# A change to a kernel

A Trainium2 kernel in Tile. Each change is traced through the code before it is run; then its result is given, and at the end why.

## The inputs

From the reference program:

~~~python
kernel_name = 'mk_xattn_ffn_d1_seqx_r4_6fd75a'
~~~

The reference program's inputs, by name, type and shape:

~~~text
x: float32 [1, 2048, 256]
ctx_1024: float32 [1, 1601, 256]
mask_BxS2_bk0: bool [1, 1601]
L0_xattn_ln_x_g: float32 [256]
L0_xattn_ln_x_b: float32 [256]
L0_xattn_ln_l_g: float32 [256]
L0_xattn_ln_l_b: float32 [256]
L0_xattn_q_gamma: float32 [64]
L0_xattn_k_gamma: float32 [64]
L0_xattn_W_q: float32 [256, 256]
L0_xattn_W_kv: float32 [256, 512]
L0_xattn_W_out: float32 [256, 256]
L0_xattn_b_out: float32 [256]
L0_ffn_w1: float32 [1024, 256]
L0_ffn_conv_w: float32 [1024, 1, 3]
L0_ffn_conv_b: float32 [1024]
L0_ffn_w2: float32 [256, 1024]
~~~

## The kernel

This version passes the check below. Lines that stand in the diff are not repeated here, as marked.

~~~python
from contextlib import ExitStack
import concourse.bass as bass
import concourse.tile as tile
from concourse import mybir
from concourse.bass import ts
from concourse.masks import make_identity
from concourse._compat import with_exitstack
F32 = mybir.dt.float32
BF16 = mybir.dt.bfloat16
U8 = mybir.dt.uint8
AF = mybir.ActivationFunctionType
ALU = mybir.AluOpType
AX = mybir.AxisListType
PSUM = bass.MemoryType.PSUM
P = 128
FMAX = 3.4028234663852886e38
MAGIC = 12582912.0
LN_EPS = 1e-5
RMS_EPS = 1e-8
QUANT_EPS = 1e-5
@with_exitstack
def kernel_body(
    ctx: ExitStack,
    tc: tile.TileContext,
    x: bass.AP,
    latent_ctx: bass.AP,
    mask: bass.AP,
    ln_x_g: bass.AP,
    ln_x_b: bass.AP,
    ln_l_g: bass.AP,
    ln_l_b: bass.AP,
    q_gamma: bass.AP,
    k_gamma: bass.AP,
    w_q: bass.AP,
    w_kv: bass.AP,
    w_out: bass.AP,
    b_out: bass.AP,
    w1: bass.AP,
    conv_w: bass.AP,
    conv_b: bass.AP,
    w2: bass.AP,
    out: bass.AP,
):
    nc = tc.nc
    _, NL, D = x.shape
    NX = latent_ctx.shape[1]
    DH = q_gamma.shape[0]
    H = D // DH
    NPAIR = H * DH // P
# ... lines 50 to 79 stand in the diff
    w2T = const.tile([P, NH, D], BF16, name="w2T")
# ... lines 81 to 112 stand in the diff
            groups.append((False, a, n // P, P) if n >= P else (False, a, 1, n))
        order = [0] + list(range(NL // 512, len(groups))) + list(range(1, NL // 512))
        groups = [groups[i] for i in order]
        toks = {}
        def load(i):
            latent, t0, nb, rows = groups[i]
            t = pw.tile([P, 4, D], F32, tag="tok", name="tok", bufs=3)
            if latent:
                nc.sync.dma_start(t, x_t[:, t0 // P : t0 // P + 4, :])
            else:
                nc.sync.dma_start(
                    t[:rows, :nb, :],
                    latent_ctx[0, t0 : t0 + nb * rows, :].rearrange("(b p) d -> p b d", p=rows),
                )
            toks[i] = t
        load(0)
        load(1)
        def column(name, src):
            t = pro.tile([P, ND], F32, name=name)
            nc.scalar.dma_start(t, src.rearrange("(c p) -> p c", p=P))
            return t
        def head_column(name, src):
            t = pro.tile([P, 1], F32, name=name)
            for i in range(P // DH):
                nc.scalar.dma_start(t[i * DH : (i + 1) * DH, :], src.rearrange("(d o) -> d o", o=1))
            return t
        lg, lb = column("lg", ln_l_g), column("lb", ln_l_b)
        wkv_sb = pro.tile([P, ND, 2 * D], F32, name="wkv_sb")
        nc.scalar.dma_start(wkv_sb, w_kv.rearrange("(c p) o -> p c o", p=P))
        wq_sb = pro.tile([P, ND, D], F32, name="wq_sb")
# ... lines 143 to 151 stand in the diff
        if NX % P:
# ... lines 153 to 165 stand in the diff
            st = pw.tile([P, 4, 6], F32, tag="st", name="st")
            mv = pw.tile([P, 4, 2], F32, tag="mv", name="mv")
            rs = pw.tile([P, 4], F32, tag="rs", name="rs")
# ... lines 169 to 183 stand in the diff
        feats = {}
        def to_features(i):
            latent, _, nb, rows = groups[i]
            g, b_ = (lg, lb) if latent else (xg, xb)
# ... lines 188 to 239 stand in the diff
                        kv[:rows, b, :], feat[:, c, c0 + b * rows : c0 + (b + 1) * rows],
# ... lines 241 to 300 stand in the diff
        for i in range(n):
# ... lines 302 to 407 stand in the diff
                for c in range(ND):
# ... lines 409 to 466 stand in the diff
            for a in range(NH):
                nc.tensor.transpose(tp[:, ts(a, P)], wi[:, a, ts(c, P)], ident16)
            nc.scalar.copy(w1T[:, c, :], tp)
        def transpose_w2(box, hf):
            wi = box["wi"].rearrange("p (a d) -> p a d", a=ND)
            tp = bank("tw2", [P, NH // 2, D], BF16)
            for i in range(NH // 2):
                for a in range(ND):
                    nc.tensor.transpose(
# ... lines 476 to 521 stand in the diff
        box = {}
        def hidden(c):
            ph = ps_h.tile([P, 2, 512], F32, tag="ph", name="ph")
            for j in range(2):
                for k in range(ND):
                    nc.tensor.matmul(
                        ph[:, j, : G + 2], w1T[:, k, ts(c + j, P)], xq_all[:, k, t0 : t0 + G + 2],
                        start=(k == 0), stop=(k == ND - 1),
                    )
            h = fp.tile([P, 2, G + 2], F32, tag="h", name="h", bufs=3)
            nc.vector.tensor_tensor(
                h, ph[:, :, : G + 2],
                ib_all[:, t0 : t0 + G + 2].unsqueeze(1).to_broadcast([P, 2, G + 2]), ALU.mult,
            )
            side = fp.tile([P, 2, G], F32, tag="side", name="side", bufs=3)
            for j in range(2):
                nc.scalar.activation(
                    t[:, c + j, :], h[:, j, 1 : G + 1], AF.Identity,
                    bias=cb_sb[:, c + j : c + j + 1], scale=cw_sb[:, c + j, 1:2],
                )
                nc.scalar.activation(
                    side[:, j, :], h[:, j, 0:G], AF.Copy, scale=cw_sb[:, c + j, 0:1]
                )
                nc.vector.scalar_tensor_tensor(
                    t[:, c + j, :], h[:, j, 2 : G + 2], cw_sb[:, c + j, 2:3], t[:, c + j, :],
                    ALU.mult, ALU.add,
                )
            nc.gpsimd.tensor_tensor(side, side, t[:, c : c + 2, :], ALU.add)
            nc.scalar.activation(t[:, c : c + 2, :], side, AF.Silu)
        def absmax():
            ac = fp.tile([P, G], F32, tag="ac", name="ac")
            nc.vector.tensor_reduce(
                ac, t.rearrange("p c t -> p t c"), AX.X, ALU.max, apply_absolute_value=True
            )
            tp = ps_f.tile([P, QPG, P], F32, tag="small", name="tpa")
            for i in range(QPG):
# ... lines 558 to 564 stand in the diff
            nc.scalar.copy(box["sb"], tb.rearrange("p i t -> p (i t)"))
        def rounding(c):
            half = t[:, ts(c, NH // 2), :]
            eng = nc.gpsimd if c == 0 else nc.vector
            eng.tensor_tensor(
                half, half, box["sb"].unsqueeze(1).to_broadcast([P, NH // 2, G]), ALU.mult
            )
            if "hq" not in box:
                box["hq"] = fp.tile([P, NH, G], BF16, tag="hq", name="hq")
            nc.vector.tensor_scalar(
                box["hq"][:, ts(c, NH // 2), :], half, MAGIC, -MAGIC, ALU.add, ALU.add
            )
        def product(i):
            qb = g * QPG + i
            py = ps_f.tile([P, D], F32, tag="py", name="py")
            for c in range(NH):
                nc.tensor.matmul(
                    py, box["hq"][:, c, ts(i, P)], w2T[:, c, :], start=(c == 0), stop=(c == NH - 1)
# ... lines 583 to 589 stand in the diff
        return first, [absmax, lambda: (rounding(1), rounding(0)), lambda: (product(0), product(1))]
    rest = []
    for g in range(NG):
        first, new = feed_forward(g)
        first[0]()
        for k, step in enumerate(first[1:]):
            if rest:
                rest.pop(0)()
            step()
        rest = new
    for step in rest:
        step()
_INS = [
    'x', 'ctx_1024', 'mask_BxS2_bk0',
    'L0_xattn_ln_x_g', 'L0_xattn_ln_x_b', 'L0_xattn_ln_l_g', 'L0_xattn_ln_l_b',
    'L0_xattn_q_gamma', 'L0_xattn_k_gamma', 'L0_xattn_W_q', 'L0_xattn_W_kv', 'L0_xattn_W_out',
    'L0_xattn_b_out', 'L0_ffn_w1', 'L0_ffn_conv_w', 'L0_ffn_conv_b', 'L0_ffn_w2',
]
_OUTS = [((1, 2048, 256), 'float32')]
def kernel(**inputs):
    import numpy as _np
    import concourse.bacc as _bacc
    import concourse.tile as _tile
    from concourse import mybir as _mybir
    from concourse.bass_utils import run_bass_kernel_spmd as _run
    nc = _bacc.Bacc("TRN2", target_bir_lowering=False, num_devices=1)
    arrays, args = {}, []
    for name in _INS:
        a = _np.ascontiguousarray(inputs[name])
        arrays[f"in_{name}_dram"] = a
        args.append(nc.dram_tensor(f"in_{name}_dram", a.shape, _mybir.dt.from_np(a.dtype), kind="ExternalInput").ap())
    for i, (shape, dtype) in enumerate(_OUTS):
        dt = _mybir.dt.from_np(_np.dtype(dtype))
        args.append(nc.dram_tensor(f"out_{i}_dram", shape, dt, kind="ExternalOutput").ap())
    with _tile.TileContext(nc) as tc:
        kernel_body(tc, *args)
    r = _run(nc, [arrays], core_ids=[0])
    got = tuple(r.results[0][f"out_{i}_dram"] for i in range(len(_OUTS)))
    return got[0]
~~~

## The check

Each version is built for the chip and then run in the instruction-level simulator with its race detector on. The run must end, and the outputs must be finite and agree with the reference within bounds. A version can fail by a data race, a semaphore race, a deadlock, NaN or inf, wrong values, a read of memory that it has not written, or a refusal by the build. The simulator fills memory that was never written with NaN and refuses most reads of bytes that still belong to an earlier tile. Tile gives a tile its slot at its first write; tiles of one tag take their slots in the order in which the code first writes them, while other ready work may be reordered; a deadlock over slots is found when the kernel is built.

## Change 1, to the kernel above

~~~diff
--- before.py
+++ after.py
@@ -50,30 +50,39 @@
     ND = D // P
     HID = w1.shape[0]
     NH = HID // P
-    NK = NX + NL
     NQB = NL // P
     G = 256
     QPG = G // P
     NG = NL // G
+    QW = 512
+    NU = NL // QW
+    NSUB = QW // P
+    assert QW == 512 and NSUB * D == NPAIR * QW
     assert D == 256 and NPAIR == 2 and NL % 512 == 0
     x_t = x.rearrange("o (n p) d -> p (o n) d", p=P)
     out_t = out.rearrange("o (n p) d -> p (o n) d", p=P)
-    xblocks = [(i * P, min(P, NX - i * P)) for i in range((NX + P - 1) // P)]
-    kblocks = xblocks + [(NX + i * P, P) for i in range(NL // P)]
+    NCB = (NX + P - 1) // P
+    NLB = NL // P
+    NKB = NCB + NLB
+    NK = NKB * P
     const = ctx.enter_context(tc.tile_pool(name="const", bufs=1))
+    sm = ctx.enter_context(tc.tile_pool(name="sm", bufs=4))
     ident = const.tile([P, P], F32, name="ident")
     make_identity(nc, ident)
     ident16 = const.tile([P, P], BF16, name="ident16")
     nc.vector.tensor_copy(ident16, ident)
     ones = const.tile([P, P], F32, name="ones")
     nc.gpsimd.memset(ones, 1.0)
-    neg_half = const.tile([P, 4], F32, name="neg_half")
-    nc.gpsimd.memset(neg_half, -0.5)
-    pos_half = const.tile([P, 2 * H], F32, name="pos_half")
-    nc.gpsimd.memset(pos_half, 0.5)
-    maskc = const.tile([P, len(xblocks)], F32, name="maskc")
     ones16 = const.tile([P, P], BF16, name="ones16")
     nc.vector.memset(ones16, 1.0)
+    neg_half = const.tile([P, 2 * H], F32, name="neg_half")
+    nc.gpsimd.memset(neg_half, -0.5)
+    def inverse_root(x, floor, op, rows, shape):
+        nc.gpsimd.tensor_scalar(x, x, floor, None, op)
+        e = neg_half[:rows, : shape[-1]] if len(shape) == 1 else neg_half[
+            :rows, : shape[0] * shape[1]
+        ].rearrange("p (a b) -> p a b", a=shape[0])
+        nc.gpsimd.tensor_tensor(x, x, e, ALU.pow)
     wo_sb = const.tile([P, ND, D], F32, name="wo_sb")
     bo_sb = const.tile([P, D], F32, name="bo_sb")
     w1T = const.tile([P, ND, HID], BF16, name="w1T")
@@ -81,32 +90,64 @@
     cw_sb = const.tile([P, NH, 3], F32, name="cw_sb")
     cb_sb = const.tile([P, NH], F32, name="cb_sb")
     w_mean = const.tile([P, 2], F32, name="w_mean")
+    maskc = const.tile([P, NCB], F32, name="maskc")
     xq_all = const.tile([P, ND, NL + 2], BF16, name="xq_all")
-    ib_all = const.tile([P, NL + 2], F32, name="ib_all")
-    x1_all = const.tile([P, NQB, D], F32, name="x1_all")
+    units1 = const.tile([P, NQB], F32, name="units1")
     for edge in (0, NL + 1):
         nc.gpsimd.memset(xq_all[:, :, edge : edge + 1], 0.0)
-        nc.gpsimd.memset(ib_all[:, edge : edge + 1], 0.0)
-    def rsqrt_eps(dst, var, n, rows=P):
-        nc.gpsimd.tensor_scalar(dst, var, LN_EPS, None, ALU.add)
-        nc.gpsimd.tensor_tensor(dst, dst, neg_half[:rows, :n], ALU.pow)
-    sm = ctx.enter_context(tc.tile_pool(name="sm", bufs=4))
+    q_un = [const.tile([P, NPAIR * QW], F32, name=f"q_un{g}") for g in range(NU)]
+    qT = [t.rearrange("p (j q) -> p j q", j=NPAIR) for t in q_un]
+    x1 = [q_un[qb // NSUB].rearrange("p (s d) -> p s d", d=D)[:, qb % NSUB, :] for qb in range(NQB)]
+    NC = QW // 32
+    sel = const.tile([P, NC], F32, name="sel")
+    nc.vector.tensor_copy(sel, ident[:, 0:NC])
+    for base in (32, 80, 112):
+        nc.vector.tensor_tensor(sel, sel, ident[:, base : base + NC], ALU.add)
+    second = const.tile([P, 1], F32, name="second")
+    nc.vector.memset(second, 0.0)
+    for base in (32, 96):
+        nc.vector.memset(second[base : base + 32, :], -1.0)
     att = ExitStack()
     keys = att.enter_context(tc.tile_pool(name="keys", bufs=1))
     kT = keys.tile([P, NPAIR, NK], F32, name="kT")
-    qT = keys.tile([P, NPAIR, NL], F32, name="qT")
-    v_sb = keys.tile([P, len(kblocks), D], F32, name="v_sb")
-    maskb = keys.tile([P, NX], F32, name="maskb")
-    wts = att.enter_context(tc.tile_pool(name="wts", bufs=1))
-    w1_sb = wts.tile([P, NH, D], F32, name="w1_sb")
-    w2_sb = wts.tile([P, ND, HID], F32, name="w2_sb")
-    with tc.tile_pool(name="pro", bufs=1) as pro, tc.tile_pool(
-        name="pw", bufs=2
-    ) as pw, tc.tile_pool(name="ps_kv", bufs=2, space=PSUM) as ps_kv, tc.tile_pool(
-        name="ps_p", bufs=4, space=PSUM
-    ) as ps_p:
-        def bank(name, shape, dtype=F32):
-            return ps_p.tile(shape, dtype, tag="bank", name=name)
+    v_sb = keys.tile([P, NKB, D], F32, name="v_sb")
+    if NX % P:
+        nc.gpsimd.memset(kT[:, :, NX : NCB * P], 0.0)
+        nc.gpsimd.memset(v_sb[:, NCB - 1, :], 0.0)
+    ring = att.enter_context(tc.tile_pool(name="ring", bufs=NCB + 1))
+    mxp = att.enter_context(tc.tile_pool(name="mxp", bufs=2))
+    ps_b = att.enter_context(tc.tile_pool(name="ps_b", bufs=3, space=PSUM))
+    ps_o = att.enter_context(tc.tile_pool(name="ps_o", bufs=1, space=PSUM))
+    ps_1 = att.enter_context(tc.tile_pool(name="ps_1", bufs=1, space=PSUM))
+    def big(name):
+        return ps_b.tile([P, 2, 512], F32, tag="big", name=name)
+    def bank(name, shape, dtype=F32):
+        return ps_1.tile(shape, dtype, tag="bank", name=name)
+    def halves(hh):
+        return slice(hh * DH, (hh + 1) * DH)
+    units = [(g, pr) for g in range(NU) for pr in range(NPAIR)]
+    mxs, staged = {}, {}
+    def raw_scores(u, j, st, start=True):
+        g, pr = units[u]
+        for hh in range(2):
+            nc.tensor.matmul(
+                st[:, hh, :], kT[halves(hh), pr, ts(j, P)], qT[g][halves(hh), pr, :],
+                start=start, stop=True,
+            )
+    def look_ahead(u, j):
+        if u not in mxs:
+            mxs[u] = mxp.tile([P, 2, NC, NKB], F32, tag="mxs", name="mxs")
+        st = big("sa")
+        raw_scores(u, j, st)
+        if j < NCB:
+            sg = ring.tile([P, 2, QW], F32, tag="sg", name="sg")
+            nc.scalar.activation(sg, st, AF.Identity, bias=maskc[:, j : j + 1])
+            staged[u, j] = st = sg
+        nc.vector.tensor_reduce(
+            mxs[u][:, :, :, j], st.rearrange("p h (c i) -> p h c i", i=32), AX.X, ALU.max,
+            apply_transpose=True,
+        )
+    with tc.tile_pool(name="pro", bufs=1) as pro, tc.tile_pool(name="pw", bufs=2) as pw:
         groups = [(True, a, 4, P) for a in range(0, NL, 512)]
         for a in range(0, NX, 512):
             n = min(512, NX - a)
@@ -143,9 +184,7 @@
         nc.scalar.dma_start(wq_sb, w_q.rearrange("(c p) o -> p c o", p=P))
         kg, qg = head_column("kg", k_gamma), head_column("qg", q_gamma)
         xg, xb = column("xg", ln_x_g), column("xb", ln_x_b)
-        mask8 = pro.tile([P, NX], U8, name="mask8")
-        nc.scalar.dma_start(mask8, mask.to_broadcast([P, NX]))
-        mask8c = pro.tile([P, len(xblocks)], U8, name="mask8c")
+        mask8c = pro.tile([P, NCB], U8, name="mask8c")
         nc.gpsimd.memset(mask8c, 0)
         full = NX // P
         nc.scalar.dma_start(mask8c[:, :full], mask[0, : full * P].rearrange("(j p) -> p j", p=P))
@@ -153,13 +192,10 @@
             nc.scalar.dma_start(
                 mask8c[: NX % P, full : full + 1], mask[0, full * P :].rearrange("(p o) -> p o", o=1)
             )
-        nc.sync.dma_start(w1_sb, w1.rearrange("(a p) d -> p a d", p=P))
-        nc.sync.dma_start(w2_sb, w2.rearrange("(a p) d -> p a d", p=P))
         nc.sync.dma_start(wo_sb, w_out.rearrange("(c p) o -> p c o", p=P))
         nc.sync.dma_start(bo_sb, b_out.rearrange("(o d) -> o d", o=1).to_broadcast([P, D]))
         nc.sync.dma_start(cw_sb, conv_w.rearrange("(c p) o k -> p c (o k)", p=P))
         nc.sync.dma_start(cb_sb, conv_b.rearrange("(c p) -> p c", p=P))
-        nc.vector.tensor_scalar(qg, qg, DH ** -0.5, None, ALU.mult)
         def normalize(i):
             latent, _, nb, rows = groups[i]
             t = toks[i]
@@ -169,15 +205,15 @@
             for b in range(nb):
                 nc.vector.bn_stats(st[:rows, b, :], t[:rows, b, :])
                 nc.vector.bn_aggr(mv[:rows, b, :], st[:rows, b, :])
-            rsqrt_eps(rs[:rows, :nb], mv[:rows, :nb, 1], nb, rows)
+            r, v = rs[:rows, :nb], mv[:rows, :nb, 1]
             if latent:
-                r2 = pw.tile([P, 4], F32, tag="r2", name="r2")
-                nc.gpsimd.tensor_tensor(r2, rs, rs, ALU.mult)
-                nc.gpsimd.tensor_tensor(r2, r2, mv[:, :, 1], ALU.mult)
-                rsqrt_eps(r2, r2, 4)
-                nc.gpsimd.tensor_tensor(rs, rs, r2, ALU.mult)
+                nc.vector.tensor_scalar(r, v, 1.0 + LN_EPS, None, ALU.mult)
+                inverse_root(r, LN_EPS * LN_EPS, ALU.add, rows, (nb,))
+            else:
+                nc.vector.tensor_copy(r, v)
+                inverse_root(r, LN_EPS, ALU.add, rows, (nb,))
             for b in range(nb):
-                nc.gpsimd.tensor_scalar(
+                nc.vector.tensor_scalar(
                     t[:rows, b, :], t[:rows, b, :], mv[:rows, b, 0:1], rs[:rows, b : b + 1],
                     ALU.subtract, ALU.mult,
                 )
@@ -188,52 +224,50 @@
             n = nb * rows
             t = toks.pop(i)
             feats[i] = pw.tile([P, ND, 512], F32, tag="feat", name="feat")
+            tp = big("tp")
             for c in range(ND):
-                tp = bank("tp", [P, 512])
                 for b in range(nb):
                     nc.tensor.transpose(
-                        tp[:, b * rows : (b + 1) * rows], t[:rows, b, ts(c, P)], ident[:rows, :rows]
+                        tp[:, c, b * rows : (b + 1) * rows], t[:rows, b, ts(c, P)],
+                        ident[:rows, :rows],
                     )
                 nc.scalar.activation(
-                    feats[i][:, c, :n], tp[:, :n], AF.Identity,
+                    feats[i][:, c, :n], tp[:, c, :n], AF.Identity,
                     bias=b_[:, c : c + 1], scale=g[:, c : c + 1],
                 )
-        def inverse_rms(src, nb, rows):
+        later = []
+        def head_norm(src, nb, rows, gamma, dst, then):
+            raw = pw.tile([P, 2, D], F32, tag="raw", name="raw", bufs=4)
             sq = pw.tile([P, 2, D], F32, tag="sq", name="sq")
-            ss = pw.tile([P, 2, H], F32, tag="ss", name="ss", bufs=3)
+            ss = pw.tile([P, 2, H], F32, tag="ss", name="ss", bufs=4)
             nc.scalar.activation(sq[:rows, :nb, :], src, AF.Square, scale=DH ** -0.5)
+            nc.scalar.copy(raw[:rows, :nb, :], src)
             nc.vector.tensor_reduce(
                 ss[:rows, :nb, :], sq[:rows, :nb, :].rearrange("p b (h d) -> p b h d", d=DH),
                 AX.X, ALU.add,
             )
-            s = ss[:rows, :nb, :].rearrange("p b h -> p (b h)")
-            nc.gpsimd.tensor_tensor(s, s, pos_half[:rows, : nb * H], ALU.pow)
-            nc.vector.tensor_scalar(s, s, RMS_EPS, None, ALU.max)
-            nc.vector.reciprocal(s, s)
-            return ss
-        later = []
-        def head_norm(src, nb, rows, gamma, dst, col, done=None):
-            ss = inverse_rms(src, nb, rows)
+            s = ss[:rows, :nb, :]
+            inverse_root(s, RMS_EPS * RMS_EPS, ALU.max, rows, (nb, H))
             def finish():
-                nn = pw.tile([P, 2, H, DH], F32, tag="nn", name="nn")
+                nn = pw.tile([P, 2, D], F32, tag="nn", name="nn")
                 nc.vector.tensor_tensor(
-                    nn[:rows, :nb], src.rearrange("p b (h d) -> p b h d", d=DH),
-                    ss[:rows, :nb, :].unsqueeze(3).to_broadcast([rows, nb, H, DH]), ALU.mult,
-                )
-                tp = bank("tph", [P, NPAIR, 2 * P])
+                    nn[:rows, :nb, :].rearrange("p b (h d) -> p b h d", d=DH),
+                    raw[:rows, :nb, :].rearrange("p b (h d) -> p b h d", d=DH),
+                    s.unsqueeze(3).to_broadcast([rows, nb, H, DH]), ALU.mult,
+                )
+                tp = ps_o.tile([P, NPAIR, 2 * P], F32, tag="ot", name="tph")
                 for b in range(nb):
-                    nf = nn[:rows, b].rearrange("p h d -> p (h d)")
                     for j in range(NPAIR):
                         nc.tensor.transpose(
-                            tp[:, j, b * rows : (b + 1) * rows], nf[:, ts(j, P)], ident[:rows, :rows]
+                            tp[:, j, b * rows : (b + 1) * rows], nn[:rows, b, ts(j, P)],
+                            ident[:rows, :rows],
                         )
-                n = nb * rows
-                nc.scalar.activation(
-                    dst[:, :, col : col + n], tp[:, :, :n], AF.Copy, scale=gamma
-                )
+                nc.scalar.activation(dst, tp[:, :, : nb * rows], AF.Copy, scale=gamma)
+                then()
             later.append(finish)
+        ready = []
         def project_kv(j, nb, rows, feat, c0):
-            kv = ps_kv.tile([P, 2, 2 * D], F32, tag="kv", name="kv")
+            kv = big("kv")
             for b in range(nb):
                 for c in range(ND):
                     nc.tensor.matmul(
@@ -241,60 +275,64 @@
                         wkv_sb[:, c, :], start=(c == 0), stop=(c == ND - 1),
                     )
             nc.scalar.copy(v_sb[:rows, j : j + nb, :], kv[:rows, :nb, D:])
-            head_norm(kv[:rows, :nb, :D], nb, rows, kg, kT, kblocks[j][0])
+            head_norm(
+                kv[:rows, :nb, :D], nb, rows, kg, kT[:, :, j * P : j * P + nb * rows],
+                lambda: ready.extend(range(j, j + nb)),
+            )
         def project_q(qb, feat, c0):
-            qp = ps_kv.tile([P, 2, 2 * D], F32, tag="kv", name="qp")
+            qp = bank("qp", [P, 2, D])
             for b in range(2):
                 for c in range(ND):
                     nc.tensor.matmul(
-                        qp[:, b, :D], feat[:, c, c0 + b * P : c0 + (b + 1) * P], wq_sb[:, c, :],
+                        qp[:, b, :], feat[:, c, c0 + b * P : c0 + (b + 1) * P], wq_sb[:, c, :],
                         start=(c == 0), stop=(c == ND - 1),
                     )
-            head_norm(qp[:, :, :D], 2, P, qg, qT, qb * P)
+            g, s = divmod(qb, NSUB)
+            head_norm(qp, 2, P, qg, qT[g][:, :, s * P : (s + 2) * P], lambda: None)
         def parts(i):
             latent, t0, nb, rows = groups[i]
             feat = feats.pop(i)
+            if latent:
+                for b in range(0, nb, 2):
+                    yield lambda b=b: project_q(t0 // P + b, feat, b * P)
             for b in range(0, nb, 2):
                 n = min(2, nb - b)
-                j = t0 // P + b + (len(xblocks) if latent else 0)
+                j = t0 // P + b + (NCB if latent else 0)
                 yield lambda j=j, n=n, b=b: project_kv(j, n, rows, feat, b * P)
-                if latent:
-                    yield lambda b=b: project_q(t0 // P + b, feat, b * P)
         normalize(0)
+        nc.vector.tensor_scalar(qg, qg, DH ** -0.5, None, ALU.mult)
         to_features(0)
         normalize(1)
-        nc.vector.tensor_scalar(maskb, mask8, FMAX, -FMAX, ALU.mult, ALU.add)
         nc.vector.tensor_scalar(maskc, mask8c, FMAX, -FMAX, ALU.mult, ALU.add)
         for i in range(len(groups)):
             if i + 2 < len(groups):
                 load(i + 2)
             for n, part in enumerate(parts(i)):
                 part()
-                if len(later) > 1:
-                    later.pop(0)()
                 if n == 0 and i + 1 < len(groups):
                     to_features(i + 1)
                     if i + 2 < len(groups):
                         normalize(i + 2)
-        while later:
-            later.pop(0)()
-    QW = 512
-    NU = NL // QW
-    NSUB = QW // P
+                if len(later) > 2:
+                    later.pop(0)()
+                for _ in range(min(2, len(ready))):
+                    look_ahead(0, ready.pop(0))
+        while later or ready:
+            if later:
+                later.pop(0)()
+            if ready:
+                look_ahead(0, ready.pop(0))
     tasks = []
     def run_tasks(n):
         for _ in range(min(n, len(tasks))):
             tasks.pop(0)()
-    def quant_scales(amax, i, n):
+    def quant_scales(amax, i, n, unit):
         nc.vector.tensor_scalar(amax, amax, QUANT_EPS, None, ALU.max)
         sc = sm.tile([P, QPG], F32, tag="qsc", name="qsc")
         nc.vector.reciprocal(sc[:, :n], amax)
         nc.vector.tensor_scalar(sc[:, :n], sc[:, :n], 127.0, None, ALU.mult)
-        unit = sm.tile([P, QPG], F32, tag="unit", name="unit", bufs=6)
-        nc.vector.tensor_scalar(
-            unit[:, :n], amax, w_mean[:, i : i + 1], 1.0 / 127.0, ALU.mult, ALU.mult
-        )
-        return sc, unit
+        nc.vector.tensor_scalar(unit, amax, w_mean[:, i : i + 1], 1.0 / 127.0, ALU.mult, ALU.mult)
+        return sc
     def broadcast_rows(tp, cols):
         n = cols.shape[1]
         cm = sm.tile([P, QPG, P], F32, tag="cm", name="cm", bufs=2)
@@ -302,106 +340,83 @@
             nc.gpsimd.tensor_scalar(cm[:, i, :], ones, cols[:, i : i + 1], None, ALU.mult)
             nc.tensor.transpose(tp[:, i, :], cm[:, i, :], ident)
     with att:
-        wk = att.enter_context(tc.tile_pool(name="wk", bufs=2))
+        wk = att.enter_context(tc.tile_pool(name="wk", bufs=1))
         ptp = att.enter_context(tc.tile_pool(name="ptp", bufs=4))
         acp = att.enter_context(tc.tile_pool(name="acp", bufs=2))
-        ps_t = att.enter_context(tc.tile_pool(name="ps_t", bufs=2, space=PSUM))
-        ps_o = att.enter_context(tc.tile_pool(name="ps_o", bufs=1, space=PSUM))
-        ps_1 = att.enter_context(tc.tile_pool(name="ps_1", bufs=3, space=PSUM))
-        def bank(name, shape, dtype=F32):
-            return ps_1.tile(shape, dtype, tag="bank", name=name)
-        spans = [(a, min(512, NX - a), True) for a in range(0, NX, 512)]
-        spans += [(NX + a, 512, False) for a in range(0, NL, 512)]
-        units = [(g, pr) for g in range(NU) for pr in range(NPAIR)]
-        def halves(hh):
-            return slice(hh * DH, (hh + 1) * DH)
-        packs = [keys.tile([P, NSUB, 2, DH], BF16, name=f"pack{i}") for i in range(2)]
-        for pk in packs:
-            nc.vector.memset(pk, 0.0)
-        def max_steps(u):
-            g, pr = units[u]
-            pk = packs[u % 2]
-            for sub in range(NSUB):
-                qb = g * NSUB + sub
-                mx = sm.tile([P, 2, len(spans)], F32, tag="mx", name="mx")
-                for i, (k0, n, masked) in enumerate(spans):
-                    scs = [bank(f"sc{hh}", [P, 512]) for hh in range(2)]
-                    for hh in range(2):
-                        nc.tensor.matmul(
-                            scs[hh][:, :n], qT[halves(hh), pr, ts(qb, P)],
-                            kT[halves(hh), pr, k0 : k0 + n], start=True, stop=True,
-                        )
-                    for hh in range(2):
-                        if masked:
-                            junk = wk.tile([P, 512], F32, tag="junk", name="junk")
-                            nc.vector.tensor_tensor_reduce(
-                                out=junk[:, :n], in0=scs[hh][:, :n], in1=maskb[:, k0 : k0 + n],
-                                scale=1.0, scalar=-FMAX, op0=ALU.add, op1=ALU.max,
-                                accum_out=mx[:, hh, i : i + 1],
-                            )
-                        else:
-                            nc.vector.tensor_reduce(
-                                mx[:, hh, i : i + 1], scs[hh][:, :n], AX.X, ALU.max
-                            )
-                    if i == len(spans) - 1:
-                        nm = sm.tile([P, 2], F32, tag="nm", name="nm")
-                        nc.vector.tensor_reduce(nm, mx, AX.X, ALU.max, negate=True)
-                        nc.vector.tensor_copy(pk[:, sub, :, 0], nm)
-                        nc.vector.tensor_tensor(
-                            pk[:, sub, :, 1], nm, pk[:, sub, :, 0], ALU.subtract
-                        )
-                    yield
-        def max_rows(u):
-            pk = packs[u % 2]
-            tp = bank("tpm", [P, NSUB, P], BF16)
-            for sub in range(NSUB):
-                nc.tensor.transpose(
-                    tp[:, sub, :], pk[:, sub, :, :].rearrange("p a b -> p (a b)"), ident16
-                )
-            mrow = wk.tile([P, QW], BF16, tag="mrow", name="mrow")
-            nc.scalar.copy(mrow, tp.rearrange("p a b -> p (a b)"))
-            return mrow
-        def scores_t(u, j, mrow):
-            g, pr = units[u]
-            k0, rows = kblocks[j]
-            st = ps_t.tile([P, 2, QW], F32, tag="st", name="st")
+        shifts = {}
+        def column_maxima(u):
+            m1 = sm.tile([P, 2 * NC], F32, tag="m1", name="m1", bufs=2)
+            nc.vector.tensor_reduce(
+                m1, mxs.pop(u).rearrange("p h c j -> p (h c) j"), AX.X, ALU.max
+            )
+            m4 = sm.tile([P, 4, 2 * NC], F32, tag="m4", name="m4", bufs=2)
+            nc.vector.tensor_copy(m4, m1.unsqueeze(1).to_broadcast([P, 4, 2 * NC]))
+            return m4
+        def row_maxima(m4):
+            tp = bank("tpm", [P, P])
+            nc.tensor.transpose(tp, m4.rearrange("p a b -> p (a b)"), ident)
+            nm = sm.tile([P, 32], F32, tag="nm", name="nm", bufs=2)
+            nc.vector.tensor_reduce(
+                nm, tp.rearrange("p (a i) -> p i a", a=4), AX.X, ALU.max, negate=True
+            )
+            hi = sm.tile([P, 32], BF16, tag="hi", name="hi", bufs=2)
+            nc.vector.tensor_copy(hi, nm)
+            val = sm.tile([P, 32], F32, tag="val", name="val", bufs=2)
+            nc.vector.scalar_tensor_tensor(val, hi, second, nm, ALU.mult, ALU.add)
+            rows = wk.tile([P, NC, 32], BF16, tag="rows", name="rows", bufs=2)
+            nc.vector.tensor_tensor(
+                rows, val.unsqueeze(1).to_broadcast([P, NC, 32]),
+                sel.unsqueeze(2).to_broadcast([P, NC, 32]), ALU.mult,
+            )
+            return rows.rearrange("p c i -> p (c i)")
+        def shift(st, rows, stop):
             for hh in range(2):
                 nc.tensor.matmul(
-                    st[:rows, hh, :], ones16[halves(hh), :rows], mrow[halves(hh), :],
-                    start=True, stop=False,
-                )
-            for hh in range(2):
-                nc.tensor.matmul(
-                    st[:rows, hh, :], kT[halves(hh), pr, k0 : k0 + rows],
-                    qT[halves(hh), pr, ts(g, QW)], start=False, stop=True,
-                )
+                    st[:, hh, :], ones16[halves(hh), :], rows[halves(hh), :], start=True, stop=stop
+                )
+        def spread_shift(u, rows):
+            st = big("sh")
+            shift(st, rows, True)
+            nb = wk.tile([P, 2, QW], F32, tag="nb", name="nb")
+            nc.scalar.copy(nb, st)
+            shifts[u] = (rows, nb)
+        def probabilities(u, j):
+            rows, nb = shifts[u]
             pt = ptp.tile([P, 2, QW], F32, tag="pt", name="pt")
-            if j < len(xblocks):
-                nc.scalar.activation(pt[:rows], st[:rows], AF.Exp, bias=maskc[:rows, j : j + 1])
+            if (u, j) in staged:
+                st = staged.pop((u, j))
+                nc.vector.tensor_tensor(st, st, nb, ALU.add)
             else:
-                nc.scalar.activation(pt[:rows], st[:rows], AF.Exp)
+                st = big("st")
+                shift(st, rows, False)
+                raw_scores(u, j, st, start=False)
+            nc.scalar.activation(pt, st, AF.Exp)
             return pt
-        def attend(u, j, pt, ot, acc):
+        def attend(u, j, pt, ot, acc, first, last):
             g, pr = units[u]
-            rows = kblocks[j][1]
-            if j == 0:
+            if first:
                 nc.gpsimd.tensor_copy(acc, pt)
             else:
-                nc.gpsimd.tensor_tensor(acc[:rows], acc[:rows], pt[:rows], ALU.add)
+                nc.gpsimd.tensor_tensor(acc, acc, pt, ALU.add)
             for hh in range(2):
                 h = 2 * pr + hh
                 nc.tensor.matmul(
-                    ot[halves(hh), :], v_sb[:rows, j, h * DH : (h + 1) * DH], pt[:rows, hh, :],
-                    start=(j == 0), stop=(j == len(kblocks) - 1),
-                )
-        def normalize_rows(ot, acc, dst):
-            dn = bank("dn", [P, QW])
-            for hh in range(2):
-                nc.tensor.matmul(dn[halves(hh), :], ones[:, :DH], acc[:, hh, :], start=True, stop=True)
-            rd = wk.tile([P, QW], F32, tag="rd", name="rd")
-            nc.vector.reciprocal(rd, dn)
-            nc.vector.tensor_tensor(dst, ot, rd, ALU.mult)
-        def finish_block(qb, oT, sub, xres):
+                    ot[halves(hh), :], v_sb[:, j, h * DH : (h + 1) * DH], pt[:, hh, :],
+                    start=first, stop=last,
+                )
+        def finish_unit(ot, acc, dst):
+            nc.scalar.copy(dst, ot)
+            def divide():
+                dn = bank("dn", [P, QW])
+                for hh in range(2):
+                    nc.tensor.matmul(
+                        dn[halves(hh), :], ones[:, :DH], acc[:, hh, :], start=True, stop=True
+                    )
+                rd = wk.tile([P, QW], F32, tag="rd", name="rd")
+                nc.vector.reciprocal(rd, dn)
+                nc.vector.tensor_tensor(dst, dst, rd, ALU.mult)
+            tasks.append(divide)
+        def finish_block(qb, oT, sub):
             box = {}
             def project_out():
                 po = bank("po", [P, D])
@@ -409,58 +424,59 @@
                     nc.tensor.matmul(
                         po, oT[:, c, ts(sub, P)], wo_sb[:, c, :], start=(c == 0), stop=(c == ND - 1)
                     )
-                x1 = x1_all[:, qb, :]
-                nc.vector.tensor_tensor(x1, po, xres, ALU.add)
+                nc.vector.tensor_tensor(x1[qb], po, x1[qb], ALU.add)
                 st = sm.tile([P, 6], F32, tag="st3", name="st3")
                 mv = sm.tile([P, 2], F32, tag="mv3", name="mv3")
-                rs = sm.tile([P, 1], F32, tag="rs3", name="rs3")
-                nc.vector.bn_stats(st, x1)
+                nc.vector.bn_stats(st, x1[qb])
                 nc.vector.bn_aggr(mv, st)
-                rsqrt_eps(rs, mv[:, 1:2], 1)
-                box["mv"], box["rs"] = mv, rs
+                inverse_root(mv[:, 1:2], LN_EPS, ALU.add, P, (1,))
+                box["mv"], box["rs"] = mv, mv[:, 1:2]
             def quantize():
                 y = wk.tile([P, D], F32, tag="y", name="y")
                 nc.vector.tensor_scalar(
-                    y, x1_all[:, qb, :], box["mv"][:, 0:1], box["rs"], ALU.subtract, ALU.mult
+                    y, x1[qb], box["mv"][:, 0:1], box["rs"], ALU.subtract, ALU.mult
                 )
                 am = sm.tile([P, 1], F32, tag="am1", name="am1")
                 nc.vector.tensor_reduce(am, y, AX.X, ALU.max, apply_absolute_value=True)
-                sc, unit = quant_scales(am, 0, 1)
+                sc = quant_scales(am, 0, 1, units1[:, qb : qb + 1])
                 nc.vector.tensor_scalar(y, y, sc[:, 0:1], MAGIC, ALU.mult, ALU.add)
                 yq = wk.tile([P, D], BF16, tag="yq", name="yq")
                 nc.vector.tensor_scalar(yq, y, -MAGIC, None, ALU.add)
-                box["yq"], box["unit"] = yq, unit
+                box["yq"] = yq
             def spread():
                 t0 = 1 + qb * P
                 tp = bank("tpq", [P, ND, P], BF16)
                 for c in range(ND):
                     nc.tensor.transpose(tp[:, c, :], box["yq"][:, ts(c, P)], ident16)
                 nc.scalar.copy(xq_all[:, :, t0 : t0 + P], tp)
-                tb = bank("tpb", [P, 1, P])
-                broadcast_rows(tb, box["unit"][:, 0:1])
-                nc.scalar.copy(ib_all[:, t0 : t0 + P], tb[:, 0, :])
             tasks.extend([project_out, quantize, spread])
-        def quantize_weight(w_sb, i):
-            flat = w_sb.rearrange("p a d -> p (a d)")
-            half = flat.shape[1] // 2
-            box = {}
+        def quantize_weight(src, i):
+            w_sb, box = [], {}
+            def load():
+                for k in range(2):
+                    t = ring.tile([P, 2 * QW], F32, tag="sg", name="w_sb")
+                    nc.sync.dma_start(t.rearrange("p (a d) -> p a d", d=src.shape[2]), src[:, k])
+                    w_sb.append(t)
             def mean():
-                part = sm.tile([P, 1], F32, tag="part", name="part")
-                nc.vector.tensor_reduce(part, flat, AX.X, ALU.add, apply_absolute_value=True)
+                part = sm.tile([P, 2], F32, tag="part", name="part")
+                for k in range(2):
+                    nc.vector.tensor_reduce(
+                        part[:, k : k + 1], w_sb[k], AX.X, ALU.add, apply_absolute_value=True
+                    )
+                nc.vector.tensor_tensor(part[:, 0:1], part[:, 0:1], part[:, 1:2], ALU.add)
                 tot = bank("tot", [P, 1])
-                nc.tensor.matmul(tot, ones, part, start=True, stop=True)
+                nc.tensor.matmul(tot, ones, part[:, 0:1], start=True, stop=True)
                 wm = w_mean[:, i : i + 1]
                 nc.vector.tensor_scalar(wm, tot, 1.0 / (D * HID), QUANT_EPS, ALU.mult, ALU.max)
                 box["wr"] = sm.tile([P, 1], F32, tag="wr", name="wr")
                 nc.vector.reciprocal(box["wr"], wm)
-                box["wi"] = wts.tile([P, flat.shape[1]], BF16, tag="wi", name="wi")
+                box["wi"] = ring.tile([P, 4 * QW], BF16, tag="sg", name="wi")
             def part(k):
-                f = flat[:, ts(k, half)]
+                f = w_sb[k]
                 nc.vector.tensor_scalar(f, f, box["wr"], MAGIC, ALU.mult, ALU.add)
                 nc.vector.tensor_scalar(f, f, MAGIC + 1.0, MAGIC - 1.0, ALU.min, ALU.max)
-                nc.vector.tensor_scalar(box["wi"][:, ts(k, half)], f, -MAGIC, None, ALU.add)
-            tasks.extend([mean, lambda: part(0), lambda: part(1)])
-            return box
+                nc.vector.tensor_scalar(box["wi"][:, ts(k, 2 * QW)], f, -MAGIC, None, ALU.add)
+            return box, [load], [mean, lambda: part(0), lambda: part(1)]
         def transpose_w1(box, c):
             wi = box["wi"].rearrange("p (a d) -> p a d", a=NH)
             tp = bank("tw1", [P, HID], BF16)
@@ -476,46 +492,70 @@
                         tp[:, i, ts(a, P)], wi[:, a, ts(hf * (NH // 2) + i, P)], ident16
                     )
             nc.scalar.copy(w2T[:, ts(hf, NH // 2), :], tp)
-        box1 = quantize_weight(w1_sb, 0)
-        tasks.extend([lambda c=c: transpose_w1(box1, c) for c in range(ND)])
-        box2 = quantize_weight(w2_sb, 1)
-        tasks.extend([lambda c=c: transpose_w2(box2, c) for c in range(2)])
-        for _ in max_steps(0):
-            pass
-        mrow = max_rows(0)
-        oT = None
-        xres = []
-        for u, (g, pr) in enumerate(units):
-            ahead = max_steps(u + 1) if u + 1 < len(units) else iter(())
-            if pr == 0:
-                oT = wk.tile([P, NPAIR, QW], F32, tag="oT", name="oT")
-                xres = []
-                for sub in range(NSUB):
-                    xr = wk.tile([P, D], F32, tag="xres", name="xres", bufs=2 * NSUB)
-                    nc.sync.dma_start(xr, x_t[:, g * NSUB + sub, :])
-                    nc.gpsimd.tensor_tensor(xr, xr, bo_sb, ALU.add)
-                    xres.append(xr)
-            ot = ps_o.tile([P, QW], F32, tag="ot", name="ot")
-            acc = acp.tile([P, 2, QW], F32, tag="acc", name="acc")
-            pts = {0: scores_t(u, 0, mrow)}
-            for j in range(len(kblocks)):
-                if j + 1 < len(kblocks):
-                    pts[j + 1] = scores_t(u, j + 1, mrow)
-                next(ahead, None)
-                attend(u, j, pts.pop(j), ot, acc)
-                run_tasks(1)
-            for _ in ahead:
-                pass
+        def weight_tasks():
+            box1, load1, rest1 = quantize_weight(w1.rearrange("(k a p) d -> p k a d", p=P, k=2), 0)
+            box2, load2, rest2 = quantize_weight(w2.rearrange("(k a p) d -> p k a d", p=P, k=2), 1)
+            tasks.extend(load1 + load2 + rest1)
+            tasks.extend([lambda c=c: transpose_w1(box1, c) for c in range(ND)])
+            tasks.extend(rest2)
+            tasks.extend([lambda c=c: transpose_w2(box2, c) for c in range(2)])
+        order = []
+        for i in range(max(NCB, NLB)):
+            order += [i] * (i < NCB) + [NCB + i] * (i < NLB)
+        AHEAD = 2
+        EARLY = 3
+        steps = [(u, i) for u in range(len(units)) for i in range(NKB)]
+        spread_shift(0, row_maxima(column_maxima(0)))
+        pts = {}
+        def prepare(k):
+            if k < len(steps):
+                u, i = steps[k]
+                pts[k] = probabilities(u, order[i])
+        for k in range(AHEAD):
+            prepare(k)
+        oT = m4 = ot = acc = None
+        for k, (u, i) in enumerate(steps):
+            g, pr = units[u]
+            if i == 0:
+                if pr == 0:
+                    oT = wk.tile([P, NPAIR, QW], F32, tag="oT", name="oT")
+                ot = ps_o.tile([P, QW], F32, tag="ot", name="ot")
+                acc = acp.tile([P, 2, QW], F32, tag="acc", name="acc")
+                if u == len(units) - 1:
+                    weight_tasks()
             if u + 1 < len(units):
-                mrow = max_rows(u + 1)
-            normalize_rows(ot, acc, oT[:, pr, :])
-            if pr == NPAIR - 1:
-                for sub in range(NSUB):
-                    finish_block(g * NSUB + sub, oT, sub, xres[sub])
+                lo, hi = (min(NKB, n * NKB // (NKB - EARLY)) for n in (i, i + 1))
+                for n in range(lo, hi):
+                    look_ahead(u + 1, order[n])
+                if i == NKB - EARLY:
+                    m4 = column_maxima(u + 1)
+            prepare(k + AHEAD) if i + AHEAD < NKB else None
+            attend(u, order[i], pts.pop(k), ot, acc, i == 0, i == NKB - 1)
+            if u + 1 < len(units) and i == NKB - EARLY:
+                spread_shift(u + 1, row_maxima(m4))
+            if i + AHEAD >= NKB:
+                prepare(k + AHEAD)
+            run_tasks(1)
+            if i == NKB - 1:
+                finish_unit(ot, acc, oT[:, pr, :])
+                if pr == NPAIR - 1:
+                    nc.sync.dma_start(
+                        q_un[g].rearrange("p (s d) -> p s d", d=D), x_t[:, ts(g, NSUB), :]
+                    )
+                    for sub in range(NSUB):
+                        nc.gpsimd.tensor_tensor(x1[g * NSUB + sub], x1[g * NSUB + sub], bo_sb, ALU.add)
+                        finish_block(g * NSUB + sub, oT, sub)
         run_tasks(len(tasks))
     fp = ctx.enter_context(tc.tile_pool(name="fp", bufs=2))
     ps_h = ctx.enter_context(tc.tile_pool(name="ps_h", bufs=2, space=PSUM))
     ps_f = ctx.enter_context(tc.tile_pool(name="ps_f", bufs=2, space=PSUM))
+    ib_all = fp.tile([P, NL + 2], F32, name="ib_all", bufs=1)
+    for edge in (0, NL + 1):
+        nc.gpsimd.memset(ib_all[:, edge : edge + 1], 0.0)
+    for qb in range(0, NQB, QPG):
+        tb = ps_f.tile([P, QPG, P], F32, tag="small", name="tpb")
+        broadcast_rows(tb, units1[:, qb : qb + QPG])
+        nc.scalar.copy(ib_all[:, 1 + qb * P : 1 + (qb + QPG) * P], tb.rearrange("p i t -> p (i t)"))
     def feed_forward(g):
         t0 = g * G
         t = fp.tile([P, NH, G], F32, tag="t", name="t", bufs=3)
@@ -558,7 +598,8 @@
                 nc.tensor.transpose(tp[:, i, :], ac[:, ts(i, P)], ident)
             am = sm.tile([P, QPG], F32, tag="am2", name="am2")
             nc.vector.tensor_reduce(am, tp, AX.X, ALU.max)
-            sc, box["unit"] = quant_scales(am, 1, QPG)
+            box["unit"] = sm.tile([P, QPG], F32, tag="unit", name="unit")
+            sc = quant_scales(am, 1, QPG, box["unit"])
             tb = ps_f.tile([P, QPG, P], F32, tag="small", name="tpb")
             broadcast_rows(tb, sc)
             box["sb"] = fp.tile([P, G], F32, tag="sb", name="sb")
@@ -583,7 +624,7 @@
                 )
             res = fp.tile([P, D], F32, tag="res", name="res", bufs=3)
             nc.vector.scalar_tensor_tensor(
-                res, py, box["unit"][:, i : i + 1], x1_all[:, qb, :], ALU.mult, ALU.add
+                res, py, box["unit"][:, i : i + 1], x1[qb], ALU.mult, ALU.add
             )
             nc.sync.dma_start(out_t[:, qb, :], res)
         first = [lambda c=c: hidden(c) for c in range(0, NH, 2)]
~~~

### Trace

**Step 1. Hunks in order.**
- Setup: context and latent blocks padded to NKB of 128; `maskb`, `pos_half`, `x1_all` dropped; `units1`, `q_un`, `sel`, `second` added; `neg_half` widened to 2H; `inverse_root` added.
- Pools: `keys`, `ring` (NCB+1 slots), `mxp`; PSUM `ps_b` 3 x 2 banks, `ps_o` 1, `ps_1` 1. `look_ahead` stages masked scores and takes block maxima.
- Prologue: weight loads removed; combined latent norm; `head_norm` copies to `raw`; the queues `later` and `ready` drive unit 0's look-ahead.
- `quant_scales` writes a `unit` passed by the caller.
- Attention: shift rows built from `m4`; `nb`; `finish_unit`; `x1` placed over `q_un`.
- Weights: loaded through `ring`, queued by `weight_tasks`.
- Main loop: one list of steps with AHEAD 2 and EARLY 3.
- Tail: `ib_all` moves into `fp` and is filled from `units1`.

For hand runs, NL = 2048 and D = 256 come from the output shape and the assert. NX = 1601 is taken from the shape of `ctx_1024`, and DH = 64 from two heads per pair. Then NCB = 13, NLB = 16, NKB = 29, NU = 4, with 8 units.

**Step 2. PSUM budget.** `ps_b` takes 3 x 4 KiB = 6 banks, and `ps_o` and `ps_1` one each, so 8 in all. `tph` is 2 x 256 x 4 = 2 KiB and `qp` the same; both fit a bank. The matmul halves `st[:, hh, :]` fall in separate banks, so each `start=True` clears only its own, in line with the Trainium skill's PSUM page on the zero region. `ps_h` and `ps_f` come after `att` closes. No conflict.

**Step 3. Are the shift rows right?** `apply_transpose` gives per quadrant the maximum of column 32c+i at partition i. `m4` repeats the 32 (h, c) columns four times, and the transpose puts (a, h, c) on partitions. `sel` is set on partitions 0-15, 32-47, 80-95 and 112-127: head 0 twice in the lower half, head 1 twice in the upper. `second` is -1 on 32-63 and 96-127, so `val` there is nm - hi, and elsewhere nm, cast to hi. The sum over each half is hi plus the residual. The layout agrees with `halves(hh)`.

**Step 4. Masked and padded keys.** `maskc` is 0 or -FMAX. `sg` becomes score - FMAX, which stays finite; adding `nb` leaves it about -FMAX and Exp gives 0. Any padded `kT` and `v_sb` rows are zeroed by the two memsets. Latent blocks always carry an unmasked maximum. Nothing overflows.

**Step 5. Prologue order.** For group 0, `parts` yields two `project_q` before `project_kv`; `later` is FIFO, so both query finishes precede the first `ready.extend`. `look_ahead(0, ...)` therefore reads a complete `qT[0]`. At most three `later` entries are pending against four `raw` and four `ss` slots.

**Step 6. Does the ring run short?** `order` is 0, 13, 1, 14, ... Before step 0, thirteen tiles of unit 0 are staged and `prepare(0)` uses one. At i=0 one is added: 1 + 12 = 13. At i=12, hi = 13*29//26 = 14: seven new, six old. At i=13, hi = 15: eight new, five old. Fourteen slots suffice. `column_maxima(u + 1)` runs at i=26, after i=25 reached hi = 29, and the new shift is emitted at i=26, before `prepare` of the next unit at i=27.

**Step 7. The weight tiles in the ring.** In unit 7, i=0 runs `divide`, i=1 load1 (11 staged + 2), i=2 load2 (10 + 4 = 14), and i=4 the first `wi` write (9 + 4 + 1 = 14). It fits exactly, with no slot wait on later work.

**Step 8. The weight DMA's shapes.** `t.rearrange("p (a d) -> p a d", d=src.shape[2])` uses a four-dimensional `src` of order p, k, a, d, so `shape[2]` is a, not d. With HID = 1024 (2 x QW floats per half) the destination is [128, 256, 4] against a source [128, 4, 256]; for w2 it is [128, 1024, 1] against [128, 1, 1024]. The destination is contiguous, so the flattened order is the same bytes. Whether the builder insists on equal shapes is not shown by the printed lines, and the Trainium skill does not say. This remains a possible refusal.

**Step 9. `x1` over `q_un`.** The DMA into `q_un[g]` is emitted at i=28 of the second pair. The last query read for g was in `prepare` at i=26, and Tile tracks the overlap. `oT` has one slot; its 13 tasks (a divide and 4 x 3) finish within the next unit's 29 steps, before `finish_unit` writes the next `oT`.

**Step 10. Who writes `w_mean` before its readers?** `quantize` calls `quant_scales(am, 0, 1, units1[:, qb : qb + 1])`, which issues `nc.vector.tensor_scalar(unit, amax, w_mean[:, i : i + 1], 1.0 / 127.0, ALU.mult, ALU.mult)` with i = 0. The only writer of that column is `nc.vector.tensor_scalar(wm, tot, ...)` inside `mean()`, with `wm = w_mean[:, i : i + 1]`. No memset covers the tile.

In the removed code `box1 = quantize_weight(w1_sb, 0)` put `mean` at the head of `tasks` before any block. Now `weight_tasks()` is called only under `if u == len(units) - 1`, that is u = 7.

The queue by hand: at unit 1, i=28 (g = 0, pr = 1), `finish_unit` appends `divide`, then `finish_block` appends project_out, quantize and spread for blocks 0 to 3. In unit 2, i=0 runs `divide`, i=1 `project_out`, i=2 `quantize` for block 0. That reads `w_mean[:, 0:1]`. The same holds for g = 1 in unit 4 and g = 2 in unit 6, so twelve blocks read it early.

`mean` for weight 0 runs at unit 7, i=3. Blocks 12 to 15 alone, queued at the end of unit 7, see a written mean. Tile's dependencies follow code order, so the later write cannot feed the earlier read; it would be held behind it.

The read is thus of bytes no instruction has written. If it were allowed through, NaN would go into `units1`, then by `broadcast_rows` into `ib_all` and the hidden layer.

**Step 11. Remaining places.** The latent factor 1/sqrt(v(1+e)+e²) equals the product of the two norms. `inverse_root` shapes match `neg_half` (nb*H is at most 8). `ib_all` edges are zeroed and its 2048 middle columns are filled in eight trips. Apart from the reciprocal in `mean` right after the write, `w_mean[:, 1:2]` is read only in `absmax`, after every task has run.

**Step 12. Weighing.** The early read of `w_mean` is certain on every schedule, because the code order itself places the read five units before the write. The shape disagreement in the weight DMA is only possible, and it too is emitted later in the code, at unit 7. NaN downstream would be a consequence of the unwritten read. The forecast is a failure by a read of never-written memory, first met at `quantize` of block 0.

Verdict before the run: it reads memory that it has not written, or goes out of bounds (chance of passing: 3 in 100).

### Result

The version read memory that it had not written, or went out of bounds.

~~~text
RuntimeError: Attempt to read data for sbuf tensor w_mean_80 (id: 17) accessed memory that's uninitialized
~~~

## Trying a fix

Step 10 already found this fault: the never-written bytes of `w_mean_80` are the column that `quant_scales` multiplies by for block 0. A repair has to keep that factor out of `units1` until `mean` has run; applying it once before `ib_all` is filled keeps the late weight loads.

~~~diff
--- before.py
+++ after.py
@@ -332,5 +332,6 @@
         nc.vector.reciprocal(sc[:, :n], amax)
         nc.vector.tensor_scalar(sc[:, :n], sc[:, :n], 127.0, None, ALU.mult)
-        nc.vector.tensor_scalar(unit, amax, w_mean[:, i : i + 1], 1.0 / 127.0, ALU.mult, ALU.mult)
+        factor = w_mean[:, i : i + 1] if i else 1.0
+        nc.vector.tensor_scalar(unit, amax, factor, 1.0 / 127.0, ALU.mult, ALU.mult)
         return sc
     def broadcast_rows(tp, cols):
@@ -553,4 +554,5 @@
     for edge in (0, NL + 1):
         nc.gpsimd.memset(ib_all[:, edge : edge + 1], 0.0)
+    nc.vector.tensor_scalar(units1, units1, w_mean[:, 0:1], None, ALU.mult)
     for qb in range(0, NQB, QPG):
         tb = ps_f.tile([P, QPG, P], F32, tag="small", name="tpb")
~~~

With i = 0 the early calls read only `amax`; the late multiply follows `run_tasks(len(tasks))`, so all 16 columns and `w_mean[:, 0:1]` are written by then. The product is the same up to fp32 rounding, and no tile is added. `absmax` keeps its factor, whose mean is also written. What remains is a fault hidden behind the first: the weight DMA's unequal view shapes, which the build let through, or the transposed maxima. Passing is likelier. Chance of passing: 80 in 100.

The patched version passed the check.

The pass confirms the deferred factor and settles the forecast's doubts about the DMA view shapes and the maxima for this input; the patched version was not run on a chip. The fault is cured: the multiply by `w_mean[:, 0:1]` now follows `mean`. Late weight loads, the ring and the look-ahead all stay. One small vector instruction over `units1` is added before `ib_all` is filled, and the early `quantize` calls keep a needless multiply by 1.0.

## Why change 1 failed

The deciding rule comes from the code and the message: an operand's write must precede its read in code order, because dependencies cannot carry a later write back. Before the change, `box1 = quantize_weight(w1_sb, 0)` stood before the loop and put `mean` at the head of `tasks`.

A chip would be harmed too (not run): by the code, twelve blocks' units would be scaled by leftover bytes and carried through `ib_all` into the hidden layer.

The trace in hindsight. Step 10 decided it, by the right cause.

Step 8's possible refusal is settled: the failing version was built and reached a simulator read, and the patched version keeps those DMA lines and gives right values. Step 12 weighs that doubt partly by its being emitted "later in the code, at unit 7"; a build refusal would have come before any simulated read, so only its uncertainty justified the ranking. The order of `quantize` before `mean` does not hang on NX.

To carry over. When a change moves the writer of a shared value later in the code's order, or a reader earlier, list every reader of that value and follow that order by hand, work queues included, to see which ones are now issued before the writer.
